# A change to a kernel

A Trainium2 kernel in raw Bass. Each change is traced through the code before it is run; then its result is given, and at the end why.

## The inputs

From the reference program:

~~~python
kernel_name = 'mk_macaron_d1_jaxref_r8_993668'
_drawn_inputs = setup_inputs
def setup_inputs(seed: int=0):
    np.random.seed(seed)
    _w = jnp.asarray
    def _L0_attn_setup():
        import jax, jax.numpy as jnp
        import numpy as np
        BASE_FREQUENCY = 10000.0
        LRP = 17
        MIN_L = 1.0 - LRP / 100.0
        SDT_L = (BASE_FREQUENCY - MIN_L * BASE_FREQUENCY) * 2.0
        ARM_ATTENTION = 2.0
        HEADS_DIM = 64
        def _nrope(xs, base, angle_range):
            N, T, d = xs.shape
            half = d // 2
            inv_freq = base ** (-jnp.arange(half, dtype=jnp.float32) / half)
            pos = jnp.arange(T, dtype=jnp.float32)
            scale = angle_range / jnp.maximum(T - 1, 1)
            ang = pos[:, None] * inv_freq[None, :] * scale
            cos, sin = (jnp.cos(ang), jnp.sin(ang))
            x1, x2 = (xs[..., :half], xs[..., half:])
            return jnp.concatenate([x1 * cos - x2 * sin, x1 * sin + x2 * cos], axis=-1)
        key = jax.random.key(seed)
        ks = jax.random.split(key, 9)
        B, T, E = (4, 128, 128)
        x = jax.random.normal(ks[0], (B, T, E), dtype=jnp.float32)
        def w(k):
            return jax.random.normal(k, (E, E), dtype=jnp.float32) * 0.02
        z = jnp.zeros((E,), dtype=jnp.float32)
        return {'x': x, 'Wq': w(ks[1]), 'bq': z, 'Wk': w(ks[2]), 'bk': z, 'Wv': w(ks[3]), 'bv': z, 'Wo': w(ks[4]), 'bo': z, 'nrope_freq': jnp.zeros((1,), dtype=jnp.float32)}
    _L0_attn_in = _L0_attn_setup()
    def _L0_ffn_setup():
        import jax, jax.numpy as jnp
        import numpy as np
        INT8_MAX = 127.0
        def _absmax_scale(x, axes):
            amax = jnp.max(jnp.abs(x), axis=axes, keepdims=True)
            return jnp.maximum(amax, 1e-12) / INT8_MAX
        key = jax.random.key(seed)
        k1, k2 = jax.random.split(key)
        lhs = jax.random.normal(k1, (4, 1024, 128), dtype=jnp.float32)
        rhs = jax.random.normal(k2, (128, 128), dtype=jnp.float32)
        return {'lhs': lhs, 'rhs': rhs}
    _L0_ffn_in = _L0_ffn_setup()
    _d = {'L0_attn_x': _L0_attn_in['x'], 'L0_attn_Wq': _L0_attn_in['Wq'], 'L0_attn_bq': _L0_attn_in['bq'], 'L0_attn_Wk': _L0_attn_in['Wk'], 'L0_attn_bk': _L0_attn_in['bk'], 'L0_attn_Wv': _L0_attn_in['Wv'], 'L0_attn_bv': _L0_attn_in['bv'], 'L0_attn_Wo': _L0_attn_in['Wo'], 'L0_attn_bo': _L0_attn_in['bo'], 'L0_attn_nrope_freq': _L0_attn_in['nrope_freq'], 'L0_ffn_rhs': _L0_ffn_in['rhs']}
    _x0 = _d['L0_attn_x']
    _d['L0_attn_x'] = jax.random.normal(jax.random.fold_in(jax.random.key(seed), 1), (8, 512, 128), dtype=_x0.dtype)
    del _x0
    return _d
def setup_inputs(seed=0):
    import zlib
    import numpy as np
    out = dict(_drawn_inputs(seed))
    spreads = {'L0_attn_bq': (0.0, 0.8),
     'L0_attn_bk': (0.0, 0.8),
     'L0_attn_bv': (0.0, 0.8),
     'L0_attn_bo': (0.0, 0.469)}
    factors = {'L0_attn_Wq': 8.0, 'L0_attn_Wk': 8.0, 'L0_attn_Wv': 8.0, 'L0_attn_Wo': 8.0}
    for name, (base, spread) in spreads.items():
        noise = np.random.default_rng([zlib.crc32(name.encode()), seed]).standard_normal(out[name].shape)
        drawn = base * np.exp(spread * noise) if base else spread * noise
        out[name] = jnp.asarray(drawn.astype(out[name].dtype))
    for name, factor in factors.items():
        out[name] = (out[name] * factor).astype(out[name].dtype)
    return out
~~~

## The kernel

This version passes the check below. Parts that the changes do not touch are left out, as marked.

~~~python
import concourse.bass as bass
from concourse import mybir
from contextlib import ExitStack
import math
F32 = mybir.dt.float32
F32R = mybir.dt.float32r
BF16 = mybir.dt.bfloat16
ALU = mybir.AluOpType
ACT = mybir.ActivationFunctionType
AX = mybir.AxisListType
BASE_FREQUENCY = 10000.0
MIN_L = 1.0 - 17 / 100.0
SDT_L = (BASE_FREQUENCY - MIN_L * BASE_FREQUENCY) * 2.0
# ... lines 14 to 17 left out
def macaron_block(nc, x_d, wq_d, bq_d, wk_d, bk_d, wv_d, bv_d, wo_d, bo_d, freq_d, rhs_d, out_d):
    NB, T, E = x_d.shape
    P = 128
    NT = T // P
    HD = 64
    H = E // HD
    HALF = HD // 4
    SCALE = 1.0 / math.sqrt(HD)
    VW = 96
# ... lines 27 to 30 left out
    with ctx:
# ... lines 32 to 37 left out
        ident = sb("ident", [P, P])
        ident_r = sb("ident_r", [P, P], F32R)
        ident_b = sb("ident_b", [P, P], BF16)
        ones = sb("ones", [P, P])
# ... lines 42 to 44 left out
        b_qk = sb("b_qk", [P, 2, E])
# ... lines 46 to 48 left out
        c_out = sb("c_out", [P, E])
# ... lines 50 to 57 left out
        freq = sb("freq", [P, 1])
        base = sb("base", [P, 4])
        expo = sb("expo", [P, HALF])
        inv_freq = sb("inv_freq", [P, HALF])
        pos = sb("pos", [P, NT, HALF])
        angle = sb("angle", [P, NT, HALF])
        half_angle = sb("half_angle", [P, 2, NT, HALF])
        sines = sb("sines", [P, 2, NT, HALF])
        trig = sb("trig", [P, 2, NT, HALF])
        cos2 = sb("cos2", [P, NT, H, 2, HALF])
        sin2 = sb("sin2", [P, NT, H, 2, HALF])
        half_pow = sb("half_pow", [P, 2 * NT])
        X = sb("X", [P, NB * NT, E])
        f_stats = sb("f_stats", [P, 2 * NT, 6])
        f_mv = sb("f_mv", [P, 2 * NT, 2])
        f_var = sb("f_var", [P, 2 * NT])
        f_rstd = sb("f_rstd", [P, 2 * NT])
        f_xn = sb("f_xn", [P, 2 * NT, E])
        f_shift = sb("f_shift", [P, 2 * NT])
        f_amax = sb("f_amax", [P, 2 * NT])
        f_scale = sb("f_scale", [P, 2 * NT])
        f_half = sb("f_half", [P, 2 * NT])
# ... lines 80 to 82 left out
        f_qt = sb("f_qt", [P, 2 * NT, P], BF16)
        f_y = sb("f_y", [P, 2 * NT, E])
        a_stats = sb("a_stats", [P, NT, 6])
        a_mv = sb("a_mv", [P, NT, 2])
        a_var = sb("a_var", [P, NT])
        a_rstd = sb("a_rstd", [P, NT])
        a_shift = sb("a_shift", [P, NT])
        a_xn = sb("a_xn", [P, NT, E])
        xnT = sb("xnT", [P, T])
        qk = sb("qk", [P, 2, NT, E])
        rope_c = sb("rope_c", [P, 2, NT * H, 2 * HALF])
        rope_s = sb("rope_s", [P, 2, NT * H, 2, HALF])
        q_hi = sb("q_hi", [P, NT, H, 2, HD], F32R)
        q_lo = sb("q_lo", [P, H, NT, HD + 1], F32R)
        k_hl = sb("k_hl", [P, NT, H, 2, HD], F32R)
# ... lines 98 to 100 left out
        BK = [sb(f"BK{h}", [HD + 1, T], F32R) for h in range(H)]
        V = sb("V", [P, NB * NT, H, VW])
        PT = [sb(f"PT{h}", [P, NT, T]) for h in range(H)]
# ... lines 104 to 106 left out
        SM = [pb("SM0"), pb("SM1")]
        ST = [pb("ST0"), pb("ST1")]
        OB = [pb("OB"), ST[0]]
        M0, M1, M2 = pb("M0"), pb("M1"), pb("M2")
        ld_w = sem("ld_w"); ld_w2 = sem("ld_w2"); ld_w3 = sem("ld_w3")
        x_loaded = sem("x_loaded")
        k_pool = sem("k_pool")
        k_dve = sem("k_dve")
        k_act = sem("k_act")
# ... lines 116 to 118 left out
        fa_rstd_ok = sem("fa_rstd_ok"); fe_rstd_ok = sem("fe_rstd_ok"); f_xn_a = sem("f_xn_a"); f_xn_e = sem("f_xn_e"); fa_shift_ok = sem("fa_shift_ok"); fe_shift_ok = sem("fe_shift_ok"); f_amax_ok = sem("f_amax_ok")
        f_scale_ok = sem("f_scale_ok"); f_half_ok = sem("f_half_ok"); f_inv_ok = sem("f_inv_ok"); f_xs_ok = sem("f_xs_ok")
        f_q_ok = sem("f_q_ok"); f_qtp = sem("f_qtp"); f_qt_ok = sem("f_qt_ok")
        f_mm_a = sem("f_mm_a"); f_mm_e = sem("f_mm_e")
        f_y_a = sem("f_y_a"); f_y_e = sem("f_y_e")
        x1_ok = sem("x1_ok"); a_stats_ok = sem("a_stats_ok"); a_mv_ok = sem("a_mv_ok"); a_var_ok = sem("a_var_ok")
        a_rstd_ok = sem("a_rstd_ok"); a_shift_ok = sem("a_shift_ok"); a_xn_ok = sem("a_xn_ok")
        a_xnTp = sem("a_xnTp"); xnT_ok = sem("xnT_ok")
        x1c_ok = sem("x1c_ok"); q_ps = sem("q_ps"); k_ps = sem("k_ps"); v_ps = sem("v_ps")
        q_ok = sem("q_ok"); k_ok = sem("k_ok"); v_ok = sem("v_ok")
        rope_m = [sem("rope_mq"), sem("rope_mk")]; rope_ok = [sem("rope_q"), sem("rope_k")]
        qhi_ok = sem("qhi_ok"); qlo_ok = sem("qlo_ok"); khi_ok = sem("khi_ok"); klo_ok = sem("klo_ok")
        aq_ps = [sem(f"aq_ps{h}") for h in range(H)]; ak_ps = [sem(f"ak_ps{h}") for h in range(H)]
# ... lines 132 to 134 left out
        bq_ps = [sem(f"bq_ps{h}") for h in range(H)]; bq_ok = [sem(f"bq_ok{h}") for h in range(H)]
        st_ps = [sem(f"st_ps{h}") for h in range(H)]; exp_ok = [sem(f"exp_ok{h}") for h in range(H)]
        pv_ps = [sem(f"pv_ps{h}") for h in range(H)]
        rsum_ok = [sem(f"rsum_ok{h}") for h in range(H)]; o_ok = [sem(f"o_ok{h}") for h in range(H)]
        oT_ps = sem("oT_ps"); oT_ok = sem("oT_ok"); y_ps = sem("y_ps"); x2_ok = sem("x2_ok")
        res_ok = sem("res_ok"); stored = sem("stored")
        block = ctx.enter_context(nc.Block())
# ... lines 142 to 154 stand in the diff
            for s in range(LOOP[1], LAST + 1):
                step(s)
        def cnt(stage, s, n=1):
            done = s + OFFSET[stage] + 1
            if isinstance(s, int):
                done = min(max(done, 0), NB)
            return done * n
        def prev(stage, s, n=1):
            return cnt(stage, s - 1, n)
        def rounds(s):
            return s - FIRST + 1
        def after(eng, *users):
            for ran, which, value in users:
                if ran:
                    if not isinstance(value, int) or value > 0:
                        eng.wait_ge(which, value)
                    return
        def apart(eng):
            eng.wait_ge(k_pool, 2)
        def slots(s):
            return (0 if runs("A", s) else NT), (2 * NT if runs("E", s) else NT)
        def tile_of(b, t):
            return X[:, bass.ds(b * NT + t, 1), :]
        def seq(b):
# ... lines 179 to 187 stand in the diff
                sp.dma_start(b_qk[:, i, :], bias.rearrange("(a n) -> a n", a=1).broadcast_to([P, E])).then_inc(ld_w3, 16)
            sp.dma_start(w_o[:, :], wo_d).then_inc(ld_w3, 16)
            sp.dma_start(bv_col[:, :], bv_d.rearrange("(n a) -> n a", a=1)).then_inc(ld_w3, 16)
            sp.dma_start(bo_row[:, :], bo_d.rearrange("(a n) -> a n", a=1).broadcast_to([P, E])).then_inc(ld_w3, 16)
            for b in range(1, NB):
                sp.wait_ge(x_loaded, 16 * b)
                sp.dma_start(seq(b).rearrange("p t e -> p (t e)"), x_v[b]).then_inc(x_loaded, 16)
            def step(s):
                if runs("B", s):
                    for h in range(H):
                        sp.wait_ge(ak_ok[h], cnt("B", s))
                        after(sp, (True, st_ps[h], cnt("C", s, NT)))
                        sp.dma_start(BK[h][0:HD, :].bitcast(F32), AK[h][0:HD, :].bitcast(F32)).then_inc(bk_ok[h], 16)
                if runs("E", s):
# ... lines 202 to 207 stand in the diff
        def _(pool):
            g = nc.gpsimd
            g.memset(ident[:, :], 0.0).then_inc(k_pool, 1)
            pool.wait_ge(k_pool, 1)
            g.affine_select(out=ident[:, :], in_=ident[:, :], compare_op=ALU.not_equal, fill=1.0,
                            base=0, pattern=[[-1, P]], channel_multiplier=1).then_inc(k_pool, 1)
            g.iota(pos[:, :, :], pattern=[[1, NT], [0, HALF]], base=0, channel_multiplier=NT,
                   allow_small_or_imprecise_dtypes=True).then_inc(k_pool, 1)
# ... lines 216 to 282 stand in the diff
                    if kt == 0:
                        after(act, (True, pv_ps[h], prev("C", s)))
                    a.activation(PT[h][:, kt, :], ST[kt % 2][:, :], ACT.Exp, scale=SCALE).then_inc(exp_ok[h], 1)
            def q_low(s, h):
                act.wait_ge(bq_ps[h], cnt("C", s))
                after(act, (True, st_ps[h], prev("C", s, NT)))
                a.activation(BQ[h][:, :], (M2, M0)[h][0:HD + 1, :], ACT.Copy).then_inc(bq_ok[h], 1)
            def q_operand(s, h):
                act.wait_ge(aq_ps[h], cnt("B", s))
                a.activation(AQ[h][:, :], SM[0][:, :], ACT.Copy).then_inc(aq_ok[h], 1)
            def k_operand(s, h):
                act.wait_ge(ak_ps[h], cnt("B", s))
                after(act, (True, bk_ok[h], prev("B", s, 16)))
                a.activation(AK[h][:, :], SM[1][:, :], ACT.Copy).then_inc(ak_ok[h], 1)
            def normal_rows(b, xn, sh, rstd, o, shift_ok, xn_ok, count, used):
                act.wait_ge(shift_ok, count)
                after(act, (True, *used))
                for t in range(NT):
# ... lines 301 to 311 stand in the diff
                    a.activation(oT[:, :], M2[:, :], ACT.Copy).then_inc(oT_ok, 1)
                if runs("C", s):
# ... lines 314 to 352 stand in the diff
            v = nc.vector
            n = [0]
            def const(ins):
# ... lines 356 to 373 stand in the diff
                v.tensor_scalar(half_angle[:, 0], angle[:, :, :], math.pi / (T - 1), PI_BELOW, ALU.mult, ALU.min)
                const(v.tensor_scalar(half_angle[:, 1], angle[:, :, :], -math.pi / (T - 1), math.pi / 2, ALU.mult, ALU.add))
            def ffn_weight():
                dve.wait_ge(k_pe, 1)
                const(v.tensor_copy(rhs_t[:, :], M0[:, 0:E]))
                const(v.tensor_reduce(rstat[:, 0:1], rhs_t[:, :], AX.X, ALU.max, apply_absolute_value=True))
                const(v.tensor_scalar(rstat[:, 1:2], rstat[:, 0:1], 1e-12, 1.0 / INT8_MAX, ALU.max, ALU.mult))
                const(v.reciprocal(rstat[:, 2:3], rstat[:, 1:2]))
# ... lines 382 to 387 stand in the diff
                const(v.tensor_copy(rhs_scale[:, :], M2[:, 0:E]))
            def rotary_tables():
                dve.wait_ge(k_act, 2)
                v.tensor_tensor(trig[:, 0], sines[:, 0], sines[:, 0], ALU.mult)
                const(v.tensor_tensor(trig[:, 1], sines[:, 0], sines[:, 1], ALU.mult))
                for h in range(H):
                    for j in range(2):
# ... lines 395 to 407 stand in the diff
                    v.tensor_reduce(q_lo[:, h, qt, HD:HD + 1], SM[qt % 2][:, :], AX.X, ALU.max, negate=True).then_inc(max_ok[h], 1)
            def normalise(s, h, stage):
                ob = OB[h][:, 0:NT * VW].rearrange("p (t c) -> p t c", c=VW)
                dve.wait_ge(pv_ps[h], cnt(stage, s))
                v.reciprocal(rsum[:, h, :], ob[:, :, HD]).then_inc(rsum_ok[h], 1)
                dve.wait_ge(rsum_ok[h], cnt(stage, s))
                after(dve, (True, oT_ps, prev(stage, s)))
                v.tensor_tensor(o_tok[:, :, h, :], ob[:, :, 0:HD], rsum[:, h, :].unsqueeze(2).broadcast_to([P, NT, HD]),
                                ALU.mult).then_inc(o_ok[h], 1)
            A_STATS = (fa_stats_ok, fa_mv_ok, fa_var_ok)
            L_STATS = (a_stats_ok, a_mv_ok, a_var_ok)
            E_STATS = (fe_stats_ok, fe_mv_ok, fe_var_ok)
            def statistics(b, st, mv, var, o, oks, count):
                stats_ok, mv_ok, var_ok = oks
                for t in range(NT):
                    last = v.bn_stats(st[:, o + t, :], tile_of(b, t))
                last.then_inc(stats_ok, 1)
                apart(dve)
                dve.wait_ge(stats_ok, count)
                for t in range(NT):
                    last = v.bn_aggr(mv[:, o + t, :], st[:, o + t, :])
                last.then_inc(mv_ok, 1)
                dve.wait_ge(mv_ok, count)
                v.tensor_scalar(var[:, o:o + NT], mv[:, o:o + NT, 1], LN_EPS, None, ALU.add).then_inc(var_ok, 1)
            def shift(sh, mv, rstd, o, rstd_ok, shift_ok, xn_ok, count):
# ... lines 433 to 466 stand in the diff
                v.tensor_reduce(f_amax[:, lo:hi], f_xn[:, lo:hi, :], AX.X, ALU.max, apply_absolute_value=True).then_inc(f_amax_ok, 1)
                dve.wait_ge(f_amax_ok, rounds(s))
                v.tensor_scalar(f_scale[:, lo:hi], f_amax[:, lo:hi], 1e-12, 1.0 / INT8_MAX, ALU.max, ALU.mult).then_inc(f_scale_ok, 1)
                dve.wait_ge(f_scale_ok, rounds(s))
# ... lines 471 to 483 stand in the diff
                    dve.wait_ge(y_ps, cnt("D", s))
# ... lines 485 to 514 stand in the diff
            t_ = nc.tensor
# ... lines 516 to 526 stand in the diff
                if qt == 0:
                    pe.wait_ge(aq_ok[h], cnt("C", s))
                    pe.wait_ge(ak_ok[h], cnt("C", s))
                if qt < 2 and h == 0:
                    pe.wait_ge(ak_ok[1], cnt("C", s))
# ... lines 532 to 536 left out
            def q_low(s, h):
# ... lines 538 to 542 left out
                for qt in range(NT):
                    last = t_.transpose((M2, M0)[h][0:HD + 1, qt * P:(qt + 1) * P].bitcast(F32R), q_lo[:, h, qt, :], ident_r[:, :])
                last.then_inc(bq_ps[h], 1)
            def scores(s, h, kts):
                if kts[0] == 0:
                    pe.wait_ge(bq_ok[h], cnt("C", s))
# ... lines 549 to 555 stand in the diff
                    elif h:
                        pe.wait_ge(exp_ok[0], prev("C", s, NT) + kt + 3)
                    elif kt == 0:
                        after(pe, (True, exp_ok[1], prev("C", s, NT)))
# ... lines 560 to 578 left out
            def q_operand(s, h):
                pe.wait_ge(qhi_ok, cnt("B", s))
                if h == 0:
                    after(pe, (True, max_ok[1], cnt("C", s, NT)))
                else:
                    pe.wait_ge(aq_ok[0], cnt("B", s))
                for t in range(NT):
                    last = t_.transpose(SM[0][:, t * P:(t + 1) * P].bitcast(F32R),
                                        q_hi[:, t, h, :, :].rearrange("p s d -> p (s d)"), ident_r[:, :])
                last.then_inc(aq_ps[h], 1)
            def k_operand(s, h):
                pe.wait_ge(klo_ok, cnt("B", s))
                if h:
                    pe.wait_ge(ak_ok[0], cnt("B", s))
                for t in range(NT):
                    last = t_.transpose(SM[1][:, t * P:(t + 1) * P].bitcast(F32R),
                                        k_hl[:, t, h, :, :].rearrange("p s d -> p (s d)"), ident_r[:, :])
                last.then_inc(ak_ps[h], 1)
            def step(s):
                first = isinstance(s, int) and s == FIRST
                B, C, D = runs("B", s), runs("C", s), runs("D", s)
# ... lines 600 to 605 left out
                if B:
                    pe.wait_ge(a_xn_ok, cnt("B", s))
                    after(pe, (runs("E", s - 1), f_y_e, prev("E", s)), (True, f_qt_ok, rounds(s) - 1))
                    for t in range(NT):
                        last = t_.transpose(M1[:, t * P:(t + 1) * P], a_xn[:, t, :], ident[:, :])
# ... lines 611 to 613 left out
                if D:
# ... lines 615 to 617 left out
                    for t in range(NT):
                        last = t_.transpose(M2[:, t * P:(t + 1) * P], o_tok[:, t, :, :].rearrange("p h d -> p (h d)"), ident[:, :])
                    last.then_inc(oT_ps, 1)
                if C:
                    score_for_max(s, 0, 3)
                if B:
# ... lines 624 to 630 stand in the diff
                    q_low(s, 0)
                if B:
                    project(1, M1, k_ps)
                if C:
# ... lines 635 to 638 left out
                if D:
                    pe.wait_ge(oT_ok, cnt("D", s))
                    after(pe, (C, bq_ok[0], cnt("C", s)))
                    for t in range(NT):
                        last = t_.matmul(M2[:, t * E:(t + 1) * E], oT[:, t * P:(t + 1) * P], w_o[:, :], start=True, stop=True)
# ... lines 644 to 651 left out
                    values(s, 0, 3)
                    scores(s, 1, (0, 1))
                if B:
                    q_operand(s, 0)
# ... lines 656 to 662 stand in the diff
                    last = t_.transpose(M1[:, :].bitcast(BF16)[:, t * P:(t + 1) * P], f_q[:, t, :], ident_b[:, :])
                last.then_inc(f_qtp, 1)
                if B:
                    after(pe, (C, bq_ok[1], cnt("C", s)), (True, q_ok, cnt("B", s)))
# ... lines 667 to 671 left out
                if runs("A", s):
                    after(pe, (D, x2_ok, cnt("D", s)), (C, bq_ok[0], cnt("C", s)), (True, f_y_a, prev("A", s)))
                    for t in range(NT):
                        last = t_.matmul(M2[:, t * E:(t + 1) * E], f_qt[:, t, :], rhs_q[:, :], start=True, stop=True)
                    last.then_inc(f_mm_a, 1)
                if runs("E", s):
                    for t in range(NT):
                        last = t_.matmul(M1[:, t * E:(t + 1) * E], f_qt[:, NT + t, :], rhs_q[:, :], start=True, stop=True)
# ... lines 680 to 683 left out
                    values(s, 1, 1)
                if B:
                    k_operand(s, 1)
                if C:
# ... lines 688 to 693 stand in the diff
def kernel(**inputs):
    import numpy as _np
    import concourse.bacc as _bacc
    from concourse import mybir as _mybir
# ... lines 698 to 708 left out
~~~

## The check

Each version is built for the chip and then run in the instruction-level simulator with its race detector on. The run must end, and the outputs must be finite and agree with the reference within bounds. A version can fail by a data race, a semaphore race, a deadlock, NaN or inf, wrong values, a read of memory that it has not written, or a refusal by the build. The simulator fills memory that was never written with NaN and refuses most reads of bytes that still belong to an earlier tile.

## Change 1, to the kernel above

~~~diff
--- before.py
+++ after.py
@@ -142,13 +142,13 @@
         OFFSET = {"A": 3, "L": 2, "B": 1, "C": 0, "D": -1, "E": -2}
         FIRST, LAST = -3, NB + 1
         LOOP = (2, NB - 3)
-        CONST_C, CONST_TRIG = 20, 18
+        K_RHS_QT, K_RHS_SCALE, K_BASE, K_ANGLES, K_TABLES, K_ONES_ROWS, K_BV, K_C_OUT = 8, 10, 13, 15, 17, 19, 20, 21
         def runs(stage, s):
             if not isinstance(s, int):
                 return True
             return 0 <= s + OFFSET[stage] < NB
         def steps(eng, step):
-            for s in range(FIRST, LOOP[0]):
+            for s in range(0, LOOP[0]):
                 step(s)
             with eng.Fori(*LOOP) as s:
                 step(s)
@@ -179,9 +179,9 @@
             return X[:, bass.ds(b * NT, NT), :]
         @block.sync
         def _(sp):
-            sp.dma_start(freq[:, :], freq_d.rearrange("(a n) -> a n", a=1).broadcast_to([P, 1])).then_inc(ld_w, 16)
             sp.dma_start(rhs_sb[:, :], rhs_d).then_inc(ld_w2, 16)
             sp.dma_start(seq(0).rearrange("p t e -> p (t e)"), x_v[0]).then_inc(x_loaded, 16)
+            sp.dma_start(freq[:, :], freq_d.rearrange("(a n) -> a n", a=1).broadcast_to([P, 1])).then_inc(ld_w, 16)
             for i, w in enumerate((wq_d, wk_d, wv_d)):
                 sp.dma_start(w_qkv[:, i, :], w).then_inc(ld_w3, 16)
             for i, bias in enumerate((bq_d, bk_d)):
@@ -202,6 +202,7 @@
                     sp.wait_ge(res_ok, cnt("E", s))
                     dst = out_v[bass.ds(s - 2, 1)].rearrange("b p n -> (b p) n")
                     sp.dma_start(dst, seq(s - 2).rearrange("p t e -> p (t e)")).then_inc(stored, 16)
+            step(-1)
             steps(sp, step)
             sp.wait_ge(stored, 16 * NB)
         @block.gpsimd
@@ -216,67 +217,87 @@
             g.iota(expo[:, :], pattern=[[-1, HALF]], base=0, channel_multiplier=0,
                    allow_small_or_imprecise_dtypes=True).then_inc(k_pool, 1)
             g.memset(half_pow[:, :], -0.5).then_inc(k_pool, 1)
+            def layernorm_rstd(rstd, var, n0, n1, var_ok, rstd_ok, xn_ok, count):
+                pool.wait_ge(var_ok, count)
+                after(pool, (True, xn_ok, count - 1))
+                g.tensor_tensor(rstd[:, n0:n1], var[:, n0:n1], half_pow[:, n0:n1], ALU.pow).then_inc(rstd_ok, 1)
+            def rstd_a(s):
+                layernorm_rstd(f_rstd, f_var, 0, NT, fa_var_ok, fa_rstd_ok, f_xn_a, cnt("A", s))
+            def rstd_l(s):
+                layernorm_rstd(a_rstd, a_var, 0, NT, a_var_ok, a_rstd_ok, a_xn_ok, cnt("L", s))
+            def rstd_e(s):
+                layernorm_rstd(f_rstd, f_var, NT, 2 * NT, fe_var_ok, fe_rstd_ok, f_xn_e, cnt("D", s))
+            def add_c_out(s):
+                pool.wait_ge(a_xn_ok, cnt("B", s))
+                if isinstance(s, int) and s == -1:
+                    pool.wait_ge(k_dve, K_C_OUT)
+                g.tensor_tensor(seq(s + 1), seq(s + 1), c_out[:, :].unsqueeze(1).broadcast_to([P, NT, E]),
+                                ALU.add).then_inc(x1c_ok, 1)
+            def rotate_and_split(s):
+                for i, (ready, m_ok, r_ok) in enumerate(((q_ok, rope_m[0], rope_ok[0]), (k_ok, rope_m[1], rope_ok[1]))):
+                    v = qk[:, i, :, :].rearrange("p t (h s c) -> p (t h) s c", h=H, s=2)[:, :, 1, :]
+                    v2 = v.rearrange("p n (s c) -> p n s c", s=2)
+                    sin_v = sin2[:, :, :, :, :].rearrange("p t h s c -> p (t h) s c")
+                    pool.wait_ge(ready, cnt("B", s))
+                    if isinstance(s, int) and s == -1 and i == 0:
+                        pool.wait_ge(k_dve, K_TABLES)
+                    g.tensor_tensor(rope_c[:, i], v, cos2[:, :, :, :, :].rearrange("p t h s c -> p (t h) (s c)"), ALU.mult).then_inc(m_ok, 1)
+                    for j in range(2):
+                        g.tensor_tensor(rope_s[:, i, :, j, :], v2[:, :, 1 - j, :], sin_v[:, :, j, :], ALU.mult).then_inc(m_ok, 1)
+                    pool.wait_ge(m_ok, cnt("B", s, 3))
+                    g.tensor_tensor(v, rope_c[:, i], rope_s[:, i].rearrange("p n s c -> p n (s c)"), ALU.add).then_inc(r_ok, 1)
+                q_v = qk[:, 0, :, :].rearrange("p t (h d) -> p t h d", h=H)
+                k_v = qk[:, 1, :, :].rearrange("p t (h d) -> p t h d", h=H)
+                pool.wait_ge(qhi_ok, cnt("B", s))
+                if isinstance(s, int) and s == -1:
+                    pool.wait_ge(k_pool, 6)
+                after(pool, (True, bq_ps[1], cnt("C", s)))
+                g.tensor_tensor(q_lo[:, :, :, 0:HD].rearrange("p h t d -> p t h d"), q_v,
+                                q_hi[:, :, :, 0, :].bitcast(F32), ALU.subtract).then_inc(qlo_ok, 1)
+                pool.wait_ge(khi_ok, cnt("B", s))
+                g.tensor_tensor(k_hl[:, :, :, 1, :], k_v, k_hl[:, :, :, 0, :].bitcast(F32), ALU.subtract).then_inc(klo_ok, 1)
+            def add_a(s):
+                pool.wait_ge(f_y_a, cnt("A", s))
+                g.tensor_tensor(seq(s + 3), f_y[:, 0:NT, :], seq(s + 3), ALU.add).then_inc(x1_ok, 1)
+            def add_e(s):
+                pool.wait_ge(f_y_e, cnt("E", s))
+                g.tensor_tensor(seq(s - 2), f_y[:, NT:2 * NT, :], seq(s - 2), ALU.add).then_inc(res_ok, 1)
+            def step(s):
+                if runs("B", s):
+                    add_c_out(s)
+                if runs("A", s):
+                    rstd_a(s)
+                if runs("B", s):
+                    rotate_and_split(s)
+                if runs("L", s):
+                    rstd_l(s)
+                if runs("D", s):
+                    rstd_e(s)
+                if runs("E", s):
+                    add_e(s)
+                if runs("A", s):
+                    add_a(s)
+            pool.wait_ge(k_pool, 5)
+            rstd_a(-3)
             g.memset(q_lo[:, :, :, :].bitcast(F32), 0.0).then_inc(k_pool, 1)
             g.memset(V[:, :, :, HD:VW], 1.0).then_inc(k_pool, 1)
-            def layernorm_rstd(rstd, var, n0, n1, var_ok, rstd_ok, count):
-                pool.wait_ge(var_ok, count)
-                g.tensor_tensor(rstd[:, n0:n1], var[:, n0:n1], half_pow[:, n0:n1], ALU.pow).then_inc(rstd_ok, 1)
-            def inverse_frequencies():
-                pool.wait_ge(k_dve, 6)
-                g.tensor_tensor(inv_freq[:, :], base[:, 3:4].broadcast_to([P, HALF]), expo[:, :], ALU.pow).then_inc(k_pool, 1)
-            def step(s):
-                lo, hi = slots(s)
-                if isinstance(s, int) and s == FIRST:
-                    inverse_frequencies()
-                if runs("B", s):
-                    pool.wait_ge(a_xn_ok, cnt("B", s))
-                    if isinstance(s, int) and s == -1:
-                        pool.wait_ge(k_dve, CONST_C)
-                    g.tensor_tensor(seq(s + 1), seq(s + 1), c_out[:, :].unsqueeze(1).broadcast_to([P, NT, E]),
-                                    ALU.add).then_inc(x1c_ok, 1)
-                if runs("A", s):
-                    layernorm_rstd(f_rstd, f_var, 0, NT, fa_var_ok, fa_rstd_ok, cnt("A", s))
-                if runs("B", s):
-                    for i, (ready, m_ok, r_ok) in enumerate(((q_ok, rope_m[0], rope_ok[0]), (k_ok, rope_m[1], rope_ok[1]))):
-                        v = qk[:, i, :, :].rearrange("p t (h s c) -> p (t h) s c", h=H, s=2)[:, :, 1, :]
-                        v2 = v.rearrange("p n (s c) -> p n s c", s=2)
-                        sin_v = sin2[:, :, :, :, :].rearrange("p t h s c -> p (t h) s c")
-                        pool.wait_ge(ready, cnt("B", s))
-                        if isinstance(s, int) and s == -1 and i == 0:
-                            pool.wait_ge(k_dve, CONST_TRIG)
-                        g.tensor_tensor(rope_c[:, i], v, cos2[:, :, :, :, :].rearrange("p t h s c -> p (t h) (s c)"), ALU.mult).then_inc(m_ok, 1)
-                        for j in range(2):
-                            g.tensor_tensor(rope_s[:, i, :, j, :], v2[:, :, 1 - j, :], sin_v[:, :, j, :], ALU.mult).then_inc(m_ok, 1)
-                        pool.wait_ge(m_ok, cnt("B", s, 3))
-                        g.tensor_tensor(v, rope_c[:, i], rope_s[:, i].rearrange("p n s c -> p n (s c)"), ALU.add).then_inc(r_ok, 1)
-                    q_v = qk[:, 0, :, :].rearrange("p t (h d) -> p t h d", h=H)
-                    k_v = qk[:, 1, :, :].rearrange("p t (h d) -> p t h d", h=H)
-                    pool.wait_ge(qhi_ok, cnt("B", s))
-                    if isinstance(s, int) and s == -1:
-                        pool.wait_ge(k_pool, 6)
-                    after(pool, (True, bq_ps[1], cnt("C", s)))
-                    g.tensor_tensor(q_lo[:, :, :, 0:HD].rearrange("p h t d -> p t h d"), q_v,
-                                    q_hi[:, :, :, 0, :].bitcast(F32), ALU.subtract).then_inc(qlo_ok, 1)
-                    pool.wait_ge(khi_ok, cnt("B", s))
-                    g.tensor_tensor(k_hl[:, :, :, 1, :], k_v, k_hl[:, :, :, 0, :].bitcast(F32), ALU.subtract).then_inc(klo_ok, 1)
-                if runs("L", s):
-                    layernorm_rstd(a_rstd, a_var, 0, NT, a_var_ok, a_rstd_ok, cnt("L", s))
-                if runs("D", s):
-                    layernorm_rstd(f_rstd, f_var, NT, 2 * NT, fe_var_ok, fe_rstd_ok, cnt("D", s))
-                if runs("E", s):
-                    pool.wait_ge(f_y_e, cnt("E", s))
-                    g.tensor_tensor(seq(s - 2), f_y[:, NT:2 * NT, :], seq(s - 2), ALU.add).then_inc(res_ok, 1)
-                if runs("A", s):
-                    pool.wait_ge(f_y_a, cnt("A", s))
-                    g.tensor_tensor(seq(s + 3), f_y[:, 0:NT, :], seq(s + 3), ALU.add).then_inc(x1_ok, 1)
+            rstd_a(-2)
+            pool.wait_ge(k_dve, K_BASE)
+            g.tensor_tensor(inv_freq[:, :], base[:, 3:4].broadcast_to([P, HALF]), expo[:, :], ALU.pow).then_inc(k_pool, 1)
+            add_a(-3)
+            rstd_l(-2)
+            rstd_a(-1)
+            add_a(-2)
+            add_c_out(-1)
+            rotate_and_split(-1)
+            rstd_l(-1)
+            add_a(-1)
             steps(pool, step)
         @block.scalar
         def _(act):
             a = nc.scalar
             act.wait_ge(ld_w, 16)
             a.activation(base[:, 0:1], freq[:, :], ACT.Exp, scale=-1.0).then_inc(k_act, 1)
-            act.wait_ge(k_dve, 8)
-            a.activation(sines[:, :, :, :], half_angle[:, :, :, :], ACT.Sin).then_inc(k_act, 1)
             def exponentials(s, h, kts):
                 for kt in kts:
                     act.wait_ge(st_ps[h], prev("C", s, NT) + kt + 1)
@@ -301,11 +322,38 @@
                     last = a.activation(xn[:, o + t:o + t + 1, :], tile_of(b, t), ACT.Identity, bias=sh[:, o + t:o + t + 1],
                                         scale=rstd[:, o + t:o + t + 1])
                 last.then_inc(xn_ok, 1)
+            def rows_a(s):
+                normal_rows(s + 3, f_xn, f_shift, f_rstd, 0, fa_shift_ok, f_xn_a, cnt("A", s), (f_xs_ok, rounds(s) - 1))
+            def rows_l(s):
+                normal_rows(s + 2, a_xn, a_shift, a_rstd, 0, a_shift_ok, a_xn_ok, cnt("L", s), (a_xnTp, prev("L", s)))
+            def rows_e(s):
+                normal_rows(s - 1, f_xn, f_shift, f_rstd, NT, fe_shift_ok, f_xn_e, cnt("D", s), (f_xs_ok, rounds(s)))
+            def copy_xnT(s):
+                act.wait_ge(a_xnTp, cnt("B", s))
+                after(act, (True, v_ps, prev("B", s)))
+                a.activation(xnT[:, :], M1[:, :], ACT.Copy).then_inc(xnT_ok, 1)
+            def q_high(s):
+                act.wait_ge(rope_ok[0], cnt("B", s))
+                after(act, (True, aq_ps[1], prev("B", s)))
+                a.activation(q_hi[:, :, :, :, :].rearrange("p t h s d -> p (t h) s d"),
+                             qk[:, 0, :, :].rearrange("p t (h d) -> p (t h) d", h=H).unsqueeze(2).broadcast_to([P, NT * H, 2, HD]),
+                             ACT.Copy).then_inc(qhi_ok, 1)
+            def k_high(s):
+                act.wait_ge(rope_ok[1], cnt("B", s))
+                after(act, (True, ak_ps[1], prev("B", s)))
+                a.activation(k_hl[:, :, :, 0, :], qk[:, 1, :, :].rearrange("p t (h d) -> p t h d", h=H), ACT.Copy).then_inc(khi_ok, 1)
+            def copy_f_qt(s):
+                lo, hi = slots(s)
+                act.wait_ge(f_qtp, rounds(s))
+                a.activation(f_qt[:, lo:hi, :], M1[:, :].bitcast(BF16)[:, lo * P:hi * P].rearrange("p (t n) -> p t n", n=P),
+                             ACT.Copy).then_inc(f_qt_ok, 1)
+            def copy_v(s):
+                act.wait_ge(v_ps, cnt("B", s))
+                a.activation(V[:, bass.ds((s + 1) * NT, NT), :, 0:HD], M0[:, :].rearrange("p (t h d) -> p t h d", t=NT, h=H),
+                             ACT.Copy).then_inc(v_ok, 1)
             def step(s):
                 if runs("B", s):
-                    act.wait_ge(a_xnTp, cnt("B", s))
-                    after(act, (True, v_ps, prev("B", s)))
-                    a.activation(xnT[:, :], M1[:, :], ACT.Copy).then_inc(xnT_ok, 1)
+                    copy_xnT(s)
                 if runs("D", s):
                     act.wait_ge(oT_ps, cnt("D", s))
                     after(act, (True, y_ps, prev("D", s)))
@@ -314,39 +362,44 @@
                     q_low(s, 0)
                     exponentials(s, 0, range(NT))
                 if runs("A", s):
-                    normal_rows(s + 3, f_xn, f_shift, f_rstd, 0, fa_shift_ok, f_xn_a, cnt("A", s), (f_xs_ok, rounds(s) - 1))
+                    rows_a(s)
                 if runs("B", s):
-                    act.wait_ge(rope_ok[0], cnt("B", s))
-                    after(act, (True, aq_ps[1], prev("B", s)))
-                    a.activation(q_hi[:, :, :, :, :].rearrange("p t h s d -> p (t h) s d"),
-                                 qk[:, 0, :, :].rearrange("p t (h d) -> p (t h) d", h=H).unsqueeze(2).broadcast_to([P, NT * H, 2, HD]),
-                                 ACT.Copy).then_inc(qhi_ok, 1)
+                    q_high(s)
                 if runs("C", s):
                     q_low(s, 1)
                 if runs("B", s):
-                    act.wait_ge(rope_ok[1], cnt("B", s))
-                    after(act, (True, ak_ps[1], prev("B", s)))
-                    a.activation(k_hl[:, :, :, 0, :], qk[:, 1, :, :].rearrange("p t (h d) -> p t h d", h=H), ACT.Copy).then_inc(khi_ok, 1)
+                    k_high(s)
                 if runs("C", s):
-                    exponentials(s, 1, (0, 1))
-                if runs("C", s):
-                    exponentials(s, 1, (2, 3))
-                lo, hi = slots(s)
-                act.wait_ge(f_qtp, rounds(s))
-                a.activation(f_qt[:, lo:hi, :], M1[:, :].bitcast(BF16)[:, lo * P:hi * P].rearrange("p (t n) -> p t n", n=P),
-                             ACT.Copy).then_inc(f_qt_ok, 1)
+                    exponentials(s, 1, range(NT))
+                copy_f_qt(s)
                 if runs("B", s):
                     q_operand(s, 0)
-                    act.wait_ge(v_ps, cnt("B", s))
-                    a.activation(V[:, bass.ds((s + 1) * NT, NT), :, 0:HD], M0[:, :].rearrange("p (t h d) -> p t h d", t=NT, h=H), ACT.Copy).then_inc(v_ok, 1)
-                if runs("B", s):
+                    copy_v(s)
                     k_operand(s, 0)
                     q_operand(s, 1)
                     k_operand(s, 1)
                 if runs("L", s):
-                    normal_rows(s + 2, a_xn, a_shift, a_rstd, 0, a_shift_ok, a_xn_ok, cnt("L", s), (a_xnTp, prev("L", s)))
+                    rows_l(s)
                 if runs("D", s):
-                    normal_rows(s - 1, f_xn, f_shift, f_rstd, NT, fe_shift_ok, f_xn_e, cnt("D", s), (f_xs_ok, rounds(s)))
+                    rows_e(s)
+            rows_a(-3)
+            copy_f_qt(-3)
+            act.wait_ge(k_dve, K_ANGLES)
+            a.activation(sines[:, :, :, :], half_angle[:, :, :, :], ACT.Sin).then_inc(k_act, 1)
+            rows_a(-2)
+            rows_l(-2)
+            copy_f_qt(-2)
+            copy_xnT(-1)
+            rows_a(-1)
+            q_high(-1)
+            k_high(-1)
+            copy_f_qt(-1)
+            q_operand(-1, 0)
+            k_operand(-1, 0)
+            q_operand(-1, 1)
+            k_operand(-1, 1)
+            copy_v(-1)
+            rows_l(-1)
             steps(act, step)
         @block.vector
         def _(dve):
@@ -356,18 +409,13 @@
                 n[0] += 1
                 ins.then_inc(k_dve, 1)
                 dve.wait_ge(k_dve, n[0])
-            dve.wait_ge(k_pool, 2)
-            const(v.tensor_copy(ident_r[:, :], ident[:, :]))
-            const(v.tensor_copy(ident_b[:, :], ident[:, :]))
-            for h in range(H):
-                v.memset(BK[h][HD:HD + 1, :].bitcast(F32), 1.0)
-            const(v.memset(ones[:, :], 1.0))
-            dve.wait_ge(k_act, 1)
-            dve.wait_ge(k_pool, 4)
-            const(v.tensor_scalar(base[:, 1:2], base[:, 0:1], 1.0, None, ALU.add))
-            v.tensor_scalar(expo[:, :], expo[:, :], 1.0 / HALF, None, ALU.mult)
-            const(v.reciprocal(base[:, 2:3], base[:, 1:2]))
-            const(v.tensor_scalar(base[:, 3:4], base[:, 2:3], SDT_L, MIN_L * BASE_FREQUENCY, ALU.mult, ALU.add))
+            def base_frequency():
+                dve.wait_ge(k_act, 1)
+                dve.wait_ge(k_pool, 4)
+                const(v.tensor_scalar(base[:, 1:2], base[:, 0:1], 1.0, None, ALU.add))
+                v.tensor_scalar(expo[:, :], expo[:, :], 1.0 / HALF, None, ALU.mult)
+                const(v.reciprocal(base[:, 2:3], base[:, 1:2]))
+                const(v.tensor_scalar(base[:, 3:4], base[:, 2:3], SDT_L, MIN_L * BASE_FREQUENCY, ALU.mult, ALU.add))
             def rotary_angles():
                 dve.wait_ge(k_pool, 8)
                 const(v.tensor_tensor(angle[:, :, :], pos[:, :, :], inv_freq[:, :].unsqueeze(1).broadcast_to([P, NT, HALF]), ALU.mult))
@@ -382,6 +430,7 @@
                 v.tensor_scalar(rhs_diag[:, :], ident[:, :], rstat[:, 1:2], None, ALU.mult)
                 const(v.tensor_scalar(rhs_q0[:, :], rhs_t[:, :], rstat[:, 2:3], None, ALU.mult))
                 const(v.tensor_scalar(rhs_qt[:, :], rhs_q0[:, :], ROUND, -ROUND, ALU.add, ALU.add))
+            def ffn_weight_back():
                 dve.wait_ge(k_pe, 2)
                 const(v.tensor_copy(rhs_q[:, :], M1[:, 0:E // 2].bitcast(BF16)))
                 dve.wait_ge(k_pe, 3)
@@ -395,13 +444,17 @@
                         v.tensor_scalar(cos2[:, :, h, j, :], trig[:, 0], -2.0, 1.0, ALU.mult, ALU.add)
                         last = v.tensor_scalar(sin2[:, :, h, j, :], trig[:, 1], (-2.0, 2.0)[j], None, ALU.mult)
                 const(last)
+            def attention_constants():
+                const(v.tensor_copy(ident_r[:, :], ident[:, :]))
+                for h in range(H):
+                    last = v.memset(BK[h][HD:HD + 1, :].bitcast(F32), 1.0)
+                const(last)
             def output_constant():
                 dve.wait_ge(ld_w3, 16 * 8)
                 const(v.tensor_scalar(bv_mat[:, :], ones[:, :], bv_col[:, 0:1], None, ALU.mult))
+            def output_constant_done():
                 dve.wait_ge(k_pe, 4)
                 const(v.tensor_tensor(c_out[:, :], M0[:, 0:E], bo_row[:, :], ALU.add))
-            rotary_angles()
-            ffn_weight()
             def row_max(s, h, qts):
                 for qt in qts:
                     dve.wait_ge(sm_ps[h], prev("C", s, NT) + qt + 1)
@@ -433,34 +486,38 @@
                 dve.wait_ge(rstd_ok, count)
                 after(dve, (True, xn_ok, count - 1))
                 v.scalar_tensor_tensor(sh[:, o:o + NT], mv[:, o:o + NT, 0], -1.0, rstd[:, o:o + NT], ALU.mult, ALU.mult).then_inc(shift_ok, 1)
-            def step(s):
+            def stats_a(s):
+                apart(dve)
+                dve.wait_ge(x_loaded, cnt("A", s, 16))
+                after(dve, (True, fa_shift_ok, prev("A", s)))
+                statistics(s + 3, f_stats, f_mv, f_var, 0, A_STATS, cnt("A", s))
+            def stats_l(s):
+                apart(dve)
+                dve.wait_ge(x1_ok, cnt("L", s))
+                after(dve, (True, a_shift_ok, prev("L", s)))
+                statistics(s + 2, a_stats, a_mv, a_var, 0, L_STATS, cnt("L", s))
+            def stats_e(s):
+                apart(dve)
+                dve.wait_ge(x2_ok, cnt("D", s))
+                after(dve, (True, fe_shift_ok, prev("D", s)))
+                statistics(s - 1, f_stats, f_mv, f_var, NT, E_STATS, cnt("D", s))
+            def shift_a(s):
+                shift(f_shift, f_mv, f_rstd, 0, fa_rstd_ok, fa_shift_ok, f_xn_a, cnt("A", s))
+            def shift_l(s):
+                shift(a_shift, a_mv, a_rstd, 0, a_rstd_ok, a_shift_ok, a_xn_ok, cnt("L", s))
+            def shift_e(s):
+                shift(f_shift, f_mv, f_rstd, NT, fe_rstd_ok, fe_shift_ok, f_xn_e, cnt("D", s))
+            def add_biases(s):
+                for i, (ps, bank, ok) in enumerate(((q_ps, M0, q_ok), (k_ps, M1, k_ok))):
+                    dve.wait_ge(ps, cnt("B", s))
+                    after(dve, (True, (qlo_ok, klo_ok)[i], prev("B", s)))
+                    if isinstance(s, int) and s == -1:
+                        dve.wait_ge(ld_w3, 16 * 8)
+                    v.tensor_tensor(qk[:, i, :, :], bank[:, :].rearrange("p (t e) -> p t e", t=NT),
+                                    b_qk[:, i, :].unsqueeze(1).broadcast_to([P, NT, E]), ALU.add).then_inc(ok, 1)
+            def quantise(s):
                 lo, hi = slots(s)
-                halves = [(0, s + 3)] * runs("A", s) + [(NT, s - 2)] * runs("E", s)
-                if runs("C", s):
-                    row_max(s, 0, (0,))
-                if runs("D", s):
-                    normalise(s, 1, "D")
-                if runs("C", s):
-                    row_max(s, 0, (1, 2, 3))
-                if runs("A", s):
-                    apart(dve)
-                    dve.wait_ge(x_loaded, cnt("A", s, 16))
-                    after(dve, (True, fa_shift_ok, prev("A", s)))
-                    statistics(s + 3, f_stats, f_mv, f_var, 0, A_STATS, cnt("A", s))
-                if runs("B", s):
-                    for i, (ps, bank, ok) in enumerate(((q_ps, M0, q_ok), (k_ps, M1, k_ok))):
-                        dve.wait_ge(ps, cnt("B", s))
-                        after(dve, (True, (qlo_ok, klo_ok)[i], prev("B", s)))
-                        if isinstance(s, int) and s == -1:
-                            dve.wait_ge(ld_w3, 16 * 8)
-                        v.tensor_tensor(qk[:, i, :, :], bank[:, :].rearrange("p (t e) -> p t e", t=NT),
-                                        b_qk[:, i, :].unsqueeze(1).broadcast_to([P, NT, E]), ALU.add).then_inc(ok, 1)
-                if runs("C", s):
-                    row_max(s, 1, (0, 1))
-                if runs("A", s):
-                    shift(f_shift, f_mv, f_rstd, 0, fa_rstd_ok, fa_shift_ok, f_xn_a, cnt("A", s))
-                if runs("C", s):
-                    row_max(s, 1, (2, 3))
+                halves = [0] * runs("A", s) + [NT] * runs("E", s)
                 for stage, ok in (("A", f_xn_a), ("E", f_xn_e)):
                     if runs(stage, s):
                         dve.wait_ge(ok, cnt(stage, s))
@@ -471,13 +528,42 @@
                 v.reciprocal(f_inv[:, lo:hi], f_scale[:, lo:hi]).then_inc(f_inv_ok, 1)
                 v.tensor_scalar(f_half[:, lo:hi], f_scale[:, lo:hi], 0.5, None, ALU.mult).then_inc(f_half_ok, 1)
                 dve.wait_ge(f_inv_ok, rounds(s))
-                for o, b in halves:
+                for o in halves:
                     last = v.tensor_tensor(f_xs[:, o:o + NT, :], f_xn[:, o:o + NT, :],
                                            f_inv[:, o:o + NT].unsqueeze(2).broadcast_to([P, NT, E]), ALU.mult)
                 last.then_inc(f_xs_ok, 1)
                 dve.wait_ge(f_xs_ok, rounds(s))
                 after(dve, (True, f_qtp, rounds(s) - 1))
                 v.tensor_scalar(f_q[:, lo:hi, :], f_xs[:, lo:hi, :], ROUND, -ROUND, ALU.add, ALU.add).then_inc(f_q_ok, 1)
+            def dequantise(s, o, mm, bank, ok):
+                dve.wait_ge(*mm)
+                after(dve, (runs("A", s - 1), x1_ok, prev("A", s)), (True, res_ok, prev("E", s)))
+                for t in range(NT):
+                    last = v.scalar_tensor_tensor(f_y[:, o + t, :], bank[:, t * E:(t + 1) * E], f_half[:, o + t:o + t + 1],
+                                                  rhs_scale[:, :], ALU.mult, ALU.mult)
+                last.then_inc(ok, 1)
+            def dequantise_a(s):
+                dequantise(s, 0, (f_mm_a, cnt("A", s)), M2, f_y_a)
+            def dequantise_e(s):
+                dequantise(s, NT, (f_mm_e, cnt("E", s)), M1, f_y_e)
+            def step(s):
+                if runs("C", s):
+                    row_max(s, 0, (0,))
+                if runs("D", s):
+                    normalise(s, 1, "D")
+                if runs("C", s):
+                    row_max(s, 0, (1, 2, 3))
+                if runs("A", s):
+                    stats_a(s)
+                if runs("B", s):
+                    add_biases(s)
+                if runs("C", s):
+                    row_max(s, 1, (0, 1))
+                if runs("A", s):
+                    shift_a(s)
+                if runs("C", s):
+                    row_max(s, 1, (2, 3))
+                quantise(s)
                 if runs("C", s):
                     normalise(s, 0, "C")
                 if runs("D", s):
@@ -485,30 +571,45 @@
                     dve.wait_ge(x1c_ok, cnt("D", s))
                     v.tensor_tensor(seq(s - 1), M2[:, :].rearrange("p (t e) -> p t e", t=NT), seq(s - 1), ALU.add).then_inc(x2_ok, 1)
                 if runs("L", s):
-                    apart(dve)
-                    dve.wait_ge(x1_ok, cnt("L", s))
-                    after(dve, (True, a_shift_ok, prev("L", s)))
-                    statistics(s + 2, a_stats, a_mv, a_var, 0, L_STATS, cnt("L", s))
+                    stats_l(s)
                 if runs("D", s):
-                    apart(dve)
-                    dve.wait_ge(x2_ok, cnt("D", s))
-                    after(dve, (True, fe_shift_ok, prev("D", s)))
-                    statistics(s - 1, f_stats, f_mv, f_var, NT, E_STATS, cnt("D", s))
+                    stats_e(s)
                 if runs("L", s):
-                    shift(a_shift, a_mv, a_rstd, 0, a_rstd_ok, a_shift_ok, a_xn_ok, cnt("L", s))
-                for o, stage, mm, bank, ok in ((0, "A", f_mm_a, M2, f_y_a), (NT, "E", f_mm_e, M1, f_y_e)):
-                    if runs(stage, s):
-                        dve.wait_ge(mm, cnt(stage, s))
-                        after(dve, (runs("A", s - 1), x1_ok, prev("A", s)), (True, res_ok, prev("E", s)))
-                        for t in range(NT):
-                            last = v.scalar_tensor_tensor(f_y[:, o + t, :], bank[:, t * E:(t + 1) * E], f_half[:, o + t:o + t + 1],
-                                                          rhs_scale[:, :], ALU.mult, ALU.mult)
-                        last.then_inc(ok, 1)
-                    if stage == "A" and runs("D", s):
-                        shift(f_shift, f_mv, f_rstd, NT, fe_rstd_ok, fe_shift_ok, f_xn_e, cnt("D", s))
-                if isinstance(s, int) and s == FIRST:
-                    rotary_tables()
-                    output_constant()
+                    shift_l(s)
+                if runs("A", s):
+                    dequantise_a(s)
+                if runs("D", s):
+                    shift_e(s)
+                if runs("E", s):
+                    dequantise_e(s)
+            dve.wait_ge(k_pool, 2)
+            const(v.tensor_copy(ident_b[:, :], ident[:, :]))
+            const(v.memset(ones[:, :], 1.0))
+            ffn_weight()
+            stats_a(-3)
+            ffn_weight_back()
+            base_frequency()
+            shift_a(-3)
+            stats_a(-2)
+            quantise(-3)
+            rotary_angles()
+            shift_a(-2)
+            dequantise_a(-3)
+            rotary_tables()
+            attention_constants()
+            output_constant()
+            stats_l(-2)
+            output_constant_done()
+            shift_l(-2)
+            quantise(-2)
+            stats_a(-1)
+            dequantise_a(-2)
+            shift_a(-1)
+            add_biases(-1)
+            stats_l(-1)
+            quantise(-1)
+            shift_l(-1)
+            dequantise_a(-1)
             steps(dve, step)
         @block.tensor
         def _(pe):
@@ -516,11 +617,11 @@
             pe.wait_ge(k_pool, 2)
             pe.wait_ge(ld_w2, 16)
             t_.transpose(M0[:, 0:E], rhs_sb[:, :], ident[:, :]).then_inc(k_pe, 1)
-            pe.wait_ge(k_dve, 14)
+            pe.wait_ge(k_dve, K_RHS_QT)
             t_.transpose(M1[:, 0:E // 2].bitcast(BF16), rhs_qt[:, :], ident_b[:, :]).then_inc(k_pe, 1)
             t_.matmul(M2[:, 0:E], ones[:, :], rhs_diag[:, :], start=True, stop=True).then_inc(k_pe, 1)
             def output_constant():
-                pe.wait_ge(k_dve, 19)
+                pe.wait_ge(k_dve, K_BV)
                 pe.wait_ge(ld_w3, 16 * 8)
                 t_.matmul(M0[:, 0:E], bv_mat[:, :], w_o[:, :], start=True, stop=True).then_inc(k_pe, 1)
             def score_for_max(s, h, qt):
@@ -549,7 +650,7 @@
                     pe.wait_ge(bk_ok[h], cnt("C", s, 16))
                     if isinstance(s, int) and s == 0:
                         pe.wait_ge(k_pool, 7)
-                        pe.wait_ge(k_dve, 3)
+                        pe.wait_ge(k_dve, K_ONES_ROWS)
                 for kt in kts:
                     if kt >= 2:
                         pe.wait_ge(exp_ok[h], prev("C", s, NT) + kt - 1)
@@ -624,7 +725,7 @@
                     pe.wait_ge(xnT_ok, cnt("B", s))
                     if isinstance(s, int) and s == -1:
                         pe.wait_ge(ld_w3, 16 * 8)
-                        pe.wait_ge(k_dve, CONST_C)
+                        pe.wait_ge(k_dve, K_C_OUT)
                     after(pe, (True, v_ok, prev("B", s)))
                     project(0, M0, q_ps)
                 if C:
@@ -656,7 +757,7 @@
                 if C:
                     scores(s, 1, (2, 3))
                 if first:
-                    pe.wait_ge(k_dve, 16)
+                    pe.wait_ge(k_dve, K_RHS_SCALE)
                 pe.wait_ge(f_q_ok, rounds(s))
                 after(pe, (B, k_ok, cnt("B", s)), (runs("E", s - 1), f_y_e, prev("E", s)))
                 for t in range(lo, hi):
@@ -688,6 +789,8 @@
                     values(s, 1, 2)
                 if first:
                     output_constant()
+            for s in range(FIRST, 0):
+                step(s)
             steps(pe, step)
 _INS = ["L0_attn_x", "L0_attn_Wq", "L0_attn_bq", "L0_attn_Wk", "L0_attn_bk", "L0_attn_Wv", "L0_attn_bv",
         "L0_attn_Wo", "L0_attn_bo", "L0_attn_nrope_freq", "L0_ffn_rhs"]
~~~

### Trace

1. Hunks in order.
 - Constants: `CONST_C`/`CONST_TRIG` give way to eight `K_*` thresholds on `k_dve`; `steps` starts at 0.
 - SP: the `freq` load (`ld_w`) moves behind `rhs_sb` and x[0]; an explicit `step(-1)` is added.
 - Pool: stages become functions; `layernorm_rstd` gains a wait on `xn_ok`; hand-ordered prologue.
 - ACT: same split; `Sin` moves after `copy_f_qt(-3)`; `copy_v(-1)` moves after `k_operand(-1, 1)`.
 - DVE: constants reordered; `ffn_weight` and `output_constant` each split in two; prologue by hand.
 - PE: `k_dve` thresholds renamed; steps -3..-1 run explicitly.

2. Do the thresholds match the new DVE order? Counting `const` calls: `ident_b` 1, `ones` 2. `ffn_weight`: `rhs_t` 3, `rstat` 4, 5, 6, `rhs_q0` 7, `rhs_qt` 8. `ffn_weight_back`: `rhs_q` 9, `rhs_scale` 10. `base_frequency`: 11, 12, 13. `rotary_angles`: 14, 15. `rotary_tables`: 16, 17. `attention_constants`: 18 `ident_r`, 19 ones rows of `BK`. `bv_mat` 20, `c_out` 21. The tuple 8, 10, 13, 15, 17, 19, 20, 21 agrees in every place.

3. Is `ident_r`, now at 18, written before PE reads it? Its readers are the operand transposes and `q_low`. The first is `q_operand(-1, 0)`, behind `pe.wait_ge(k_dve, K_C_OUT)` (21) in step -1. `ones` (2) and `rhs_diag` (between 6 and 7) precede the PE wait for 8. The `BK` ones rows stand behind 19. Each new position lies under its wait.

4. `k_pool`: `ident` 1, 2; `pos` 3; `expo` 4; `half_pow` 5; `q_lo` memset 6; `V` memset 7; `inv_freq` 8. `rstd_a(-3)` reads `half_pow` after `pool.wait_ge(k_pool, 5)`. `inv_freq` waits for 13, which follows the in-place scaling of `expo`. `rotary_angles` waits for 8, and `q_lo` subtraction waits for 6. The numbers keep their meaning.

5. Can the first round hang? PE supplies `k_pe` 1 from `ident` and `rhs_sb`, then 2 and 3 after `k_dve` 8. DVE reaches 8, does `stats_a(-3)` (`x_loaded` 16), then takes `k_pe` 2 and 3. `base_frequency` needs `k_act` 1, ACT's first instruction. `shift_a(-3)` needs `fa_rstd_ok` 1, Pool's first prologue instruction, needing only `fa_var_ok` 1. `rows_a(-3)` gives `f_xn_a` 1, `quantise(-3)` gives `f_q_ok` 1, PE (`k_dve` 10 already met) gives `f_qtp` 1, ACT copies `f_qt`, and PE gives `f_mm_a` 1.

6. The rotary and output constants. `stats_a(-2)` ran before `quantise(-3)`, so Pool's `rstd_a(-2)` (`fa_var_ok` 2, `f_xn_a` 1) passes, and Pool reaches `inv_freq` once `k_dve` is 13. DVE gets `k_pool` 8 and reaches 15; ACT does `Sin`, `k_act` 2. DVE takes `f_mm_a` 1 for `dequantise_a(-3)`, then reaches 20. PE's `output_constant` at the end of step -3 waits for exactly 20, after its `f_mm_a` increment. DVE does `stats_l(-2)` with `x1_ok` 1 from `add_a(-3)`, then gets `k_pe` 4. No cycle appears.

7. Second round. `shift_l(-2)` needs `a_rstd_ok` 1: Pool `rstd_l(-2)` needs only `a_var_ok` 1. ACT has done `rows_a(-2)` (`fa_shift_ok` 2, `f_xs_ok` 1), does `rows_l(-2)`, then waits for `f_qtp` 2. `quantise(-2)` needs `f_xn_a` 2, already ahead of `rows_l`. `stats_a(-1)` needs `x_loaded` 48 and `fa_shift_ok` 2. `dequantise_a(-2)` gets `f_mm_a` 2; Pool's `rstd_a(-1)` gets `fa_var_ok` 3, then `add_a(-2)` gets `f_y_a` 2.

8. Third round. PE step -1 takes `a_xn_ok` 1 and `f_qt_ok` 2, writes M1; ACT `copy_xnT(-1)`; PE projects q to M0 and k to M1. DVE `shift_a(-1)` has `fa_rstd_ok` 3, then `add_biases(-1)`. Pool rotates both operands before it waits for `qhi_ok`; ACT does `rows_a(-1)`, `q_high`, `k_high`, so `khi_ok` follows. DVE `stats_l(-1)` has `x1_ok` 2, and `quantise(-1)` has `f_xn_a` 3. PE reaches `f_qtp` 3, `f_mm_a` 3. Pool's `rstd_l(-1)` follows `klo_ok`, DVE's `shift_l(-1)` follows it, and ACT's `rows_l(-1)` is last. The round drains.

9. Does `copy_v(-1)` behind the operand copies block PE? PE's printed operand waits are `aq_ok[0]` and `ak_ok[0]`, neither a `v_ok`. The next q projection into M0 waits `v_ok, prev("B", 0)` = 1, and ACT reaches that copy without step 0. Some lines around the value projection are left out, but the diff does not change them.

10. Is any prologue buffer overwritten too soon? `f_rstd`: `rstd_a(-2)` now runs before DVE finishes round -3; the new `after(pool, (True, xn_ok, count - 1))` waits for `f_xn_a` 1, which follows both `shift_a(-3)` and ACT's scale reads. `f_var`: `stats_a(-2)` follows `shift_a(-3)`, which waited for `fa_rstd_ok` 1. `f_mv`: `fa_shift_ok` 1. `f_xn`: `f_xs_ok` 1. `f_half`: `stats_l(-2)` waits for `x1_ok` 1, which follows `f_y_a` 1 of `dequantise_a(-3)`, before `quantise(-2)`, and likewise `stats_l(-1)` for `x1_ok` 2 before `quantise(-1)`. `f_y`: `x1_ok` 1 before `dequantise_a(-2)`. `a_var`: `a_rstd_ok` 1 seen in `shift_l(-2)`. `a_xn`: `a_xnTp` 1 before `rows_l(-1)`.

11. PSUM. The Trainium skill's PSUM page says two engines on one bank and quadrant at once collide. M0: `c_out` is read before 21, and the q projection waits for 21. M1: `rhs_q` read is before 10, which PE awaits; the step -1 `f_q` transposes wait `k_ok` 1. M2: `rhs_scale` read is before 10, later matmuls wait `f_y_a` 1 and 2. The split leaves each reader under a wait.

12. SP. Steps -3 and -2 had no stage B or E, so only -1 needs calling: `ak_ok[h]` ≥ 1, `st_ps` term 0. `ld_w3` still gets 3+2+3 = 8 transfers. The moved `freq` load has its own `ld_w`. No semaphore gains a second incrementing engine.

13. Steady state. Waits added to `rstd_*` ask for the previous round's rows, which ACT finishes in the previous step, so step 0 (`f_xn_a` 3), step 2 and step 9 need nothing from later. `rstd_e` at s=1 has count 1, so the term is 0. DVE's order A, `shift_e`, E repeats the former loop. NB=8: 0..1, the loop 2..4, then 5..9 cover all steps.

14. No fault survives. The riskiest access is Pool writing `f_rstd[:, 0:NT]` for -2 beside ACT's row scaling, closed by the `xn_ok` wait. Forecast: the version passes, with residual doubt in the left-out PE lines.

Verdict before the run: it passes the check (chance of passing: 89 in 100).

### Result

The version passed the check.

## Why change 1 passed

A near version failed with a data race:

~~~text
RaceCondition: Single-core race (core 0)
WRITE(f_rstd) without proper synchronization with prior op READ(f_rstd) which is Activation instruction #2, but this WRITE is only synchronized with Activation instructions through #1.
Prior Instruction I-394 : ACT Activation wait:S[fa_shift_ok]>=1 out=[dt.float32@f_xn_set:[[1024, 128], [1, 128]]] in=[dt.float32@X_set:[[4096, 128], [1, 128]], dt.float32@f_shift_set:[[8, 128], [1, 1]], dt.float32@f_rstd_set:[[8, 128], [1, 1]], 0] func=ActivationFunctionType.Identity 
[cut]
~~~

From that version to this one:

~~~diff
--- before.py
+++ after.py
@@ -218,13 +218,14 @@
                    allow_small_or_imprecise_dtypes=True).then_inc(k_pool, 1)
             g.memset(half_pow[:, :], -0.5).then_inc(k_pool, 1)
-            def layernorm_rstd(rstd, var, n0, n1, var_ok, rstd_ok, count):
+            def layernorm_rstd(rstd, var, n0, n1, var_ok, rstd_ok, xn_ok, count):
                 pool.wait_ge(var_ok, count)
+                after(pool, (True, xn_ok, count - 1))
                 g.tensor_tensor(rstd[:, n0:n1], var[:, n0:n1], half_pow[:, n0:n1], ALU.pow).then_inc(rstd_ok, 1)
             def rstd_a(s):
-                layernorm_rstd(f_rstd, f_var, 0, NT, fa_var_ok, fa_rstd_ok, cnt("A", s))
+                layernorm_rstd(f_rstd, f_var, 0, NT, fa_var_ok, fa_rstd_ok, f_xn_a, cnt("A", s))
             def rstd_l(s):
-                layernorm_rstd(a_rstd, a_var, 0, NT, a_var_ok, a_rstd_ok, cnt("L", s))
+                layernorm_rstd(a_rstd, a_var, 0, NT, a_var_ok, a_rstd_ok, a_xn_ok, cnt("L", s))
             def rstd_e(s):
-                layernorm_rstd(f_rstd, f_var, NT, 2 * NT, fe_var_ok, fe_rstd_ok, cnt("D", s))
+                layernorm_rstd(f_rstd, f_var, NT, 2 * NT, fe_var_ok, fe_rstd_ok, f_xn_e, cnt("D", s))
             def add_c_out(s):
                 pool.wait_ge(a_xn_ok, cnt("B", s))
~~~

The most fragile spot is `f_rstd[:, 0:NT]` in the prologue. In the old step order DVE ran `quantise`, which waits on `f_xn_a`, before the next round's statistics, so `fa_var_ok` reaching its next count already implied that ACT's rows were finished.

The new prologue calls `stats_a(-2)` before `quantise(-3)`. `fa_var_ok` 2 therefore proves only that `shift_a(-3)` is past; ACT may still be reading `f_rstd` as `scale` in `rows_a(-3)`. The added `after(pool, (True, xn_ok, count - 1))` closes this: for -2 the count is 2, so Pool waits for `f_xn_a` 1, which the last row of `rows_a(-3)` increments.

The near version lacks that wait. Its message names the ACT read I-394, waiting on `fa_shift_ok` >= 1, which is the first row of `rows_a(-3)`. The write is likely `rstd_a(-2)`; the printed part does not name it. Its only ACT ordering, through Activation #1, fits the `Exp` that DVE awaited by `k_act` 1 before `stats_a(-2)`.

The deciding rule, from code and message, is that a writer needs an ordering with the last reader, not only with the producer of its input.

The trace in hindsight. The forecast was right. Step 10 decided it: it names the early `rstd_a(-2)` and the wait for `f_xn_a` 1, the very access that raced in the near version. Step 9 is false in "PE's printed operand waits are `aq_ok[0]` and `ak_ok[0]`": `qhi_ok`, `klo_ok` and `max_ok[1]` are printed too. None is a `v_ok`, and the `max_ok[1]` count at s = -1 is 0, so its conclusion stands. The recounted `k_dve` values (8, 10, 13, 15, 17, 19, 20, 21), `k_pool` 8, `x_loaded` 48, eight `ld_w3` transfers and steps 0..1, 2..4, 5..9 agree. Step 9 rested partly on left-out value-projection lines; the pass settles that doubt and step 14's for the simulator. A chip run is not run.

To carry over. When a software-pipelined prologue moves a later round's statistics ahead of the previous round's consumer, check each buffer rewritten through that chain for a wait on its last reader, because the order that a former queue position implied is gone.
